# Patch embedding, LSTM and top-2 mixture-of-experts tower

A Trainium2 kernel in raw Bass, and a series of changes to it. Each change is traced through the code, then its result is given.

The kernel projects image patches to 64 of the 65 tokens per image, runs a normalised LSTM with a residual into `h1`, and routes every token to two of 16 experts. Rows go through the DRAM buffer `sent` into 80 expert tiles, and the results are scattered to `back`. Five engine programs run side by side and are ordered by hand-placed semaphores: `slots_a` drives the token phase and `slots_b` the expert phase. At the end `sp` loads `back` in 13 steps of `CT` = 5 tokens into the four buffers `bk[q]`, `dve` adds the two gated expert rows of each token to `h1`, and `sp` stores the step to `out`. `bk_in`, `add_a`, `add_b` and `out_done` order that last loop.

## The inputs

The reference program's inputs, by name, type and shape:

~~~text
x: float32 [128, 3, 224, 224]
L0_tok_W: float32 [128, 2352]
L0_tok_b: float32 [128]
L0_tok_class_token: float32 [1, 128]
L0_tok_pos_embed: float32 [65, 128]
L0_attn_W_ih: float32 [512, 128]
L0_attn_W_hh: float32 [512, 128]
L0_attn_b_ih: float32 [512]
L0_attn_b_hh: float32 [512]
L0_ffn_router_w: float32 [16, 128]
L0_ffn_router_b: float32 [16]
L0_ffn_w1: float32 [16, 512, 128]
L0_ffn_b1: float32 [16, 512]
L0_ffn_w2: float32 [16, 128, 512]
L0_ffn_b2: float32 [16, 128]
~~~

## The kernel

This version passes the check below. Parts that the changes do not touch are left out, as marked.

~~~python
from contextlib import ExitStack
import numpy as np
import concourse.bass as bass
from concourse import mybir
P = 128
B, C, IMG, GRID, HID = 128, 3, 224, 8, 128
PATCH = IMG // GRID
IN_D = C * PATCH * PATCH
T = GRID * GRID + 1
KC = IN_D // P
KREST = IN_D - KC * P
KBIAS = 64
KS = 8
E, FF = 16, 512
FC = FF // P
TOKENS = T * B
HALVES = 2
ROWS = HALVES * P
CAP = TOKENS + ROWS
TILES_B = (2 * TOKENS - E) // ROWS + E
ROW = HID + 2
EPS = 1e-5
W_SCALE = 1024.0
G_SCALE = 256.0
E_SCALE = 256.0
PIECE = 256
PIECES = E * 2 * FF // PIECE
UG = 8
SIZES = [8] * 5 + [4] * 5 + [3, 2]
NX = 4
NPOS = 4
NP = 24
NO_ROW = float(1 << 20)
CT = 5
NO = 8
C_ID, C_TRI, C_ONE, C_IOTA, C_EBASE, C_TOK, C_BSC, C_POW, C_J = np.cumsum([0, P, P, P, UG * E, E, T, 4, 1]).tolist()
C_END = C_J + 1
def constants():
    c = np.zeros((P, C_END), np.float32)
    c[:, C_ID:C_TRI] = np.eye(P)
    c[:, C_TRI:C_ONE] = np.triu(np.ones((P, P)), 1)
    c[:, C_ONE:C_IOTA] = 1.0
    c[:, C_IOTA:C_EBASE] = np.tile(np.arange(E) - E, UG)
    c[:, C_EBASE:C_TOK] = np.arange(E) * CAP
    c[:, C_TOK:C_BSC] = 2 * (T * np.arange(P)[:, None] + np.arange(T))
    c[:, C_POW] = -0.5
    c[:, C_BSC:C_POW] = [0.5, 0.5, 1.0, 0.5]
    c[:, C_J] = ROWS * np.arange(P)
    return c
def tower(nc, x, w, w_rest, cls, pos, w_ih, w_hh, b_ih, b_hh, rw, rb, we, b1, b2, const, out):
    F32, F16, I32 = mybir.dt.float32, mybir.dt.float16, mybir.dt.int32
    ALU, ACT, AX = mybir.AluOpType, mybir.ActivationFunctionType, mybir.AxisListType
    ctx = ExitStack()
    with ctx:
        def sb(name, shape, dt=F32):
            return ctx.enter_context(nc.sbuf_tensor(name, shape, dt))
        def sem(name):
            return ctx.enter_context(nc.semaphore(name))
        sent = nc.dram_tensor("sent", [E * CAP + ROWS, ROW], F32, kind="Internal").ap()
        back = nc.dram_tensor("back", [2 * TOKENS, HID], F32, kind="Internal").ap()
        cst = sb("cst", [P, C_END])
        tri16 = sb("tri16", [P, P], F16)
        ones16 = sb("ones16", [P, P], F16)
        patches = sb("patches", [P, NX, KC + 1, P])
        xraw = [patches[:, i] for i in range(NX)]
        xhi = [sb(f"xhi{i}", [P, KS, P], F16) for i in range(2)]
        xlo = [sb(f"xlo{i}", [P, KS, P], F16) for i in range(2)]
        ws = sb("ws", [P, KC + 1 - KS, HID])
        whi = sb("whi", [P, KS, HID], F16)
        wlo = sb("wlo", [P, KS, HID], F16)
        posr = sb("posr", [P, NPOS, HID])
        lbias = sb("lbias", [HID, 3, 4])
        rws = sb("rws", [HID, E])
        rbs = sb("rbs", [P, UG, E])
        ex_hi = sb("ex_hi", [P, E, 2, FF], F16)
        ex_lo = sb("ex_lo", [P, E, 2, FF], F16)
        ex_raw = sb("ex_raw", [P, 4, PIECE])
        late = ex_lo[:, E // 2:E, :, :].rearrange("p e m f -> p (e m f)").bitcast(F32)
        ws_raw = late[:, 0:KS * HID].rearrange("p (a b) -> p a b", a=KS)
        wih = late[:, KS * HID:(KS + 4) * HID].rearrange("p (a b) -> p a b", a=4)
        whh = late[:, (KS + 4) * HID:(KS + 8) * HID].rearrange("p (a b) -> p a b", a=4)
        b1s = sb("b1s", [P, E * FC])
        h0 = sb("h0", [P, 4, HID])
        stats = sb("stats", [P, 2, 6])
        mv = sb("mv", [P, 2, 2])
        veps = sb("veps", [P, 2])
        rstd = sb("rstd", [P, 2])
        shift2 = sb("shift2", [P, 2])
        xn = sb("xn", [P, 2, HID])
        xT_hi = sb("xT_hi", [HID, 2, B], F16)
        xT_lo = sb("xT_lo", [HID, 2, B], F16)
        wih_hi = sb("wih_hi", [HID, 4, HID], F16)
        wih_lo = sb("wih_lo", [HID, 4, HID], F16)
        whh_hi = sb("whh_hi", [HID, 4, HID], F16)
        whh_lo = sb("whh_lo", [HID, 4, HID], F16)
        gate = sb("gate", [HID, 5, B])
        GATE_AT = (1, 0, 4, 2)
# ... lines 98 to 100 left out
        h2 = sb("h2", [HID, 2, B])
        h2_hi = sb("h2_hi", [HID, 2, B], F16)
        h2_lo = sb("h2_lo", [HID, 2, B], F16)
        h1 = sb("h1", [P, T, HID])
        ynT = sb("ynT", [HID, 2, B])
        pay = sb("pay", [P, NP, ROW])
# ... lines 107 to 112 left out
        own = sb("own", [P, 2, UG, E])
        mask16 = sb("mask16", [P, UG, E], F16)
        rank = sb("rank", [P, UG, E])
        second = sb("second", [P, UG])
        gates = sb("gates", [P, 2, T])
        total = sb("total", [P, T])
        tag = sb("tag", [P, T, 2])
# ... lines 120 to 130 left out
        def part(words):
            used[0] += words
            return arena[:, used[0] - words:used[0]]
# ... lines 134 to 136 left out
        yo = [part(HALVES * HID).rearrange("p (a h) -> p a h", a=HALVES) for _ in range(NO)]
        xTs = [part(ROWS).bitcast(F16) for _ in range(2)]
        hhi = [part(FC * ROWS // 2).bitcast(F16) for _ in range(4)]
        hlo = [part(FC * ROWS // 2).bitcast(F16) for _ in range(4)]
        b2r = part(4 * HID).rearrange("p (a h) -> p a h", a=4)
        bk = [patches[:, i, 0:2 * CT, :] for i in range(NX)]
        bank = [ctx.enter_context(nc.psum_tensor(f"bank{i}", [P, 512], F32)) for i in range(8)]
        ps_tok = bank[0:2]
# ... lines 145 to 147 left out
        def ps_logits(a, b):
            return ps_logit[:, a * E:b * E]
        ps_in = [b[:, 0:ROWS] for b in bank[6:8]]
        def ps_up(n, half):
            return bank[2 + 2 * (n % 2) + half]
# ... lines 153 to 157 left out
        setup_dve = sem("setup_dve")
        x_in = [sem(f"x_in{i}") for i in range(NX)]
        pos_in = [sem(f"pos_in{i}") for i in range(NPOS)]
        hi_done, lo_done, tok_done = sem("hi_done"), sem("lo_done"), sem("tok_done")
# ... lines 162 to 166 left out
        cab_done, c_done = sem("cab_done"), sem("c_done")
        tc_done, h_hi_done, h_done, h_lo_done = sem("tc_done"), sem("h_hi_done"), sem("h_done"), sem("h_lo_done")
        h_ps, h1_done = sem("h_ps"), sem("h1_done")
        yn_done = sem("yn_done")
        yT_ps, yT_done = sem("yT_ps"), sem("yT_done")
        logit_ps = sem("logit_ps")
        r_logits, r_dve, r_rank = sem("r_logits"), sem("r_dve"), sem("r_rank")
        ids_done = sem("ids_done")
        sent_done = [sem(f"sent_done{i}") for i in range(NP)]
        ex_in = [sem(f"ex_in{i}") for i in range(4)]
        ex_hi_done, ex_lo_done = sem("ex_hi_done"), sem("ex_lo_done")
        plan, plan_diagonals = sem("plan"), sem("plan_diagonals")
        plan_ps, plan_done = sem("plan_ps"), sem("plan_done")
        pad_rows = sem("pad_rows")
        pads_sp, pads_act = sem("pads_sp"), sem("pads_act")
        xt_in = [sem(f"xt_in{i}") for i in range(4)]
        b2_in = [sem(f"b2_in{i}") for i in range(4)]
        in_ps, in_hi, in_done = sem("in_ps"), sem("in_hi"), sem("in_done")
        up_ps, gelu_done, hhi_done, hlo_done = sem("up_ps"), sem("gelu_done"), sem("hhi_done"), sem("hlo_done")
        down_ps, y_done = sem("down_ps"), sem("y_done")
        tagged, dst_done = sem("tagged"), sem("dst_done")
        y_out = [sem(f"y_out{i}") for i in range(NO)]
        bk_in = [sem(f"bk_in{i}") for i in range(NX)]
        under, exp_done, gate_done = sem("under"), sem("exp_done"), sem("gate_done")
        add_a, add_b = sem("add_a"), sem("add_b")
        out_done = sem("out_done")
        N_FIRST, N_CONST = 6, 3
        R_MASK, R = 12, 16
        GROUPS = len(SIZES)
        STARTS = np.cumsum([0] + SIZES).tolist()
        LAST_SLOT = T - 1 + 6
        def slots_a(eng, step, last=LAST_SLOT):
            for n in range(-5, last + 1):
                step(n)
        def slots_b(eng, step):
            for n in range(-3, TILES_B + 3):
                step(n)
        def place(t):
            g = max(i for i in range(GROUPS) if STARTS[i] <= t)
            return g, t - STARTS[g]
        def quick(g):
            return SIZES[g] < UG
        def starting(g):
            return STARTS[g + 1] - 1 + 3
        def ready(g):
            return starting(g) + (2 if quick(g) else 4)
        def send_slots():
            slots, n, room = {}, 0, 0
            for t in range(T):
                first = ready(place(t)[0]) + 1
                if first > n:
                    n, room = first, 1
                if room == 0:
                    n, room = n + 1, (2 if n % 2 else 1) if t >= STARTS[4] else 1
                slots.setdefault(n, []).append(t)
                room -= 1
            return slots
        def through(eng, s, t):
            eng.wait_ge(s, (t + 1))
        def norms(n):
            there = [k for k, t in ((0, n + 2), (1, n - 1)) if 0 <= t <= T - 1]
            return slice(there[0], there[-1] + 1) if there else None
        def normed(n):
            return (n + 3)
        def rows_of(region, row):
            return region[bass.ds(row, ROWS), :].rearrange("(p a) w -> p a w", a=HALVES)
        def rows_sent(eng, t):
            eng.wait_ge(sent_done[t % NP], (t // NP + 1) * 32)
        def patches_in(eng, t):
            eng.wait_ge(x_in[(t - 1) % NX], ((t - 1) // NX + 1) * 32)
        block = ctx.enter_context(nc.Block())
        @block.sync
        def _(sp):
            def load_patches(t):
                q = (t - 1) % NX
                row = (t - 1) * IN_D
                sp.dma_start(xraw[q][:, 0:KC, :],
                             x[bass.ds(row, KC * P), :].rearrange("(p c) b -> p c b", c=KC)
                             ).then_inc(x_in[q], 16)
                sp.dma_start(xraw[q][0:KREST, KC, :], x[bass.ds(row + KC * P, KREST), :]
                             ).then_inc(x_in[q], 16)
# ... lines 248 to 253 left out
            def step(n):
                t = n + 6
                if 2 <= t <= T - 1:
                    if t <= NX:
                        sp.wait_ge(ones_in, t)
                    else:
                        sp.wait_ge(tok_done, (t - NX))
                        sp.wait_ge(lo_done, (t - NX))
                    load_patches(t)
                t = n + 4
# ... lines 264 to 286 left out
            sp.wait_ge(plan_done, 1)
            def step_b(n):
                j = n + 3
                if 0 <= j <= TILES_B - 1:
                    if j >= 4:
                        through(sp, in_ps, j - 4)
                        through(sp, dst_done, j - 4)
                    row = sp.value_load(tabi[0:1, 1, bass.ds(j, 1)], min_val=0, max_val=E * CAP)
                    sp.dma_start(xt[j % 4], rows_of(sent, row)).then_inc(xt_in[j % 4], 16)
                j = n + 1
                if 0 <= j <= TILES_B - 1:
                    if j >= 4:
                        through(sp, y_done, j - 4)
                    e = sp.value_load(tabi[0:1, 0, bass.ds(j, 1)], min_val=0, max_val=E - 1)
                    sp.dma_start(b2r[:, j % 4, :],
                                 b2[bass.ds(e, 1), :].rearrange("a h -> (a h)").partition_broadcast(P)
                                 ).then_inc(b2_in[j % 4], 16)
            slots_b(sp, step_b)
            for q in range(NO):
                sp.wait_ge(y_out[q], 16 * HALVES * len(range(q, TILES_B, NO)))
            steps = T // CT
            def load(m):
                q = m % NX
                if m >= NX:
                    sp.wait_ge(add_b, (m - NX + 1) * CT)
                sp.dma_start(bk[q], back.rearrange("(b r) h -> b r h", r=2 * T)
                             [:, m * 2 * CT:(m + 1) * 2 * CT, :]).then_inc(bk_in[q], 16)
            for m in range(NX):
                load(m)
            for m in range(steps):
                sp.wait_ge(add_b, (m + 1) * CT)
                sp.dma_start(out[:, m * CT:(m + 1) * CT, :], h1[:, m * CT:(m + 1) * CT, :]).then_inc(out_done, 16)
                if m + NX < steps:
                    load(m + NX)
            sp.wait_ge(out_done, 16 * steps)
        @block.scalar
        def _(act):
            act.dma_start(ws[:, 0:KC - KS, :], w[:, KS:KC, :]).then_inc(w_in, 16)
            act.dma_start(ws[0:KBIAS + 1, KC - KS, :], w_rest).then_inc(w_in, 16)
            act.dma_start(ws_raw, w[:, 0:KS, :]).then_inc(ws_in, 16)
            act.wait_ge(setup_dve, 1)
            act.activation(tc[:, 0:1], c2[:, 0:1], ACT.Tanh)
            act.wait_ge(w_in, 32)
            act.activation(ws[:, 0:KC - KS, :], ws[:, 0:KC - KS, :], ACT.Copy, scale=W_SCALE)
            act.activation(ws[0:KBIAS + 1, KC - KS, :], ws[0:KBIAS + 1, KC - KS, :], ACT.Copy,
                           scale=W_SCALE).then_inc(setup_act, 1)
            act.wait_ge(ws_in, 16)
            act.activation(whi[:, :, :], ws_raw, ACT.Copy, scale=W_SCALE).then_inc(setup_act, 1)
            def split(t, a, b):
                q, r = (t - 1) % NX, (t - 1) % 2
                return act.activation(xhi[r][:, a:b, :], xraw[q][:, a:b, :], ACT.Copy)
            def recurrent_weights():
                act.wait_ge(first_in, 16 * N_FIRST)
                act.activation(wih_hi[:, :, :], wih, ACT.Copy, scale=G_SCALE)
                act.activation(whh_hi[:, :, :], whh, ACT.Copy, scale=0.5 * G_SCALE)
                act.activation(tri16[:, :], cst[:, C_TRI:C_ONE], ACT.Copy)
                act.activation(ones16[:, :], cst[:, C_ONE:C_IOTA], ACT.Copy).then_inc(setup_act, 1)
            def step(n):
                if 0 <= n <= T - 1:
# ... lines 346 to 348 left out
                    for g in range(4):
                        last = act.activation(gate[:, GATE_AT[g], :], ps_gate[n % 2][:, g * B:(g + 1) * B], ACT.Tanh,
                                              bias=lbias[:, 2, g:g + 1],
                                              scale=(1.0 if g == 2 else 0.5) / G_SCALE)
                    last.then_inc(gates_done, 1)
                t = n - 2
                if 0 <= t <= T - 1:
# ... lines 356 to 366 left out
                if 0 <= n <= T - 1:
                    through(act, c_done, n)
                    act.activation(tc[:, :], c2, ACT.Tanh, scale=0.5).then_inc(tc_done, 1)
                if halved:
                    split(t, KS // 2, KS).then_inc(hi_done, 1)
# ... lines 372 to 374 left out
                if 0 <= t <= T - 1:
                    through(act, shift_done, t)
                    if t >= NP:
                        rows_sent(act, t - NP)
                    act.activation(pay[:, t % NP, 0:HID], h1[:, t, :], ACT.Identity, bias=shift2[:, t % 2:t % 2 + 1],
                                   scale=rstd[:, 1:2]).then_inc(yn_done, 1)
                t = n + 2
                if 0 <= t <= T - 1:
# ... lines 383 to 386 left out
                if 0 <= n <= PIECES - 1:
                    act.wait_ge(ex_in[n % 4], (n // 4 + 1) * 16)
                    flat_hi = ex_hi[:, :, :, :].rearrange("p e m f -> p (e m f)")
                    piece = ex_raw[:, n % 4, :]
                    act.activation(flat_hi[:, bass.ds(n * PIECE, PIECE)], piece, ACT.Copy, scale=E_SCALE)
                    act.activation(piece, piece, ACT.Copy, scale=E_SCALE).then_inc(ex_hi_done, 1)
            slots_a(act, step)
            act.activation(tc[:, 0:1], tc[:, 0:1], ACT.Gelu)
# ... lines 395 to 400 left out
            def gelu(n, half, e):
                act.wait_ge(up_ps, 2 * n + half + 1)
                up = ps_up(n, half)
                for i in range(2):
                    cols = slice(i * ROWS, (i + 1) * ROWS)
                    last = act.activation(up[:, cols], up[:, cols], ACT.Gelu,
                                          bias=b1s[:, bass.ds(e * FC + 2 * half + i, 1)], scale=1.0 / E_SCALE)
                last.then_inc(gelu_done, 1)
            def round_off(n, half):
                act.wait_ge(gelu_done, 2 * n + half + 1)
                if n >= 4:
                    through(act, down_ps, n - 4)
                act.activation(hhi[n % 4][:, half * 512:(half + 1) * 512], ps_up(n, half)[:, :],
                               ACT.Copy).then_inc(hhi_done, 1)
            def step_b(n):
                if 0 <= n <= TILES_B - 1:
                    e = act.value_load(tabi[0:1, 0, n:n + 1], min_val=0, max_val=E - 1)
                    gelu(n, 0, e)
                if 0 <= n - 1 <= TILES_B - 1:
                    round_off(n - 1, 1)
                if 0 <= n <= TILES_B - 1:
                    gelu(n, 1, e)
                    round_off(n, 0)
            slots_b(act, step_b)
            act.wait_ge(under, 2)
            act.activation(lg[:, :, :], lg[:, :, :], ACT.Exp)
            act.activation(top[:, 1, :], top[:, 1, :], ACT.Exp).then_inc(exp_done, 1)
        @block.vector
        def _(dve):
            for q in range(NX):
                dve.memset(xraw[q][KBIAS // 2:KBIAS, KC, :], 0.0)
                dve.memset(xraw[q][KBIAS:KBIAS + 1, KC, :], 1.0).then_inc(ones_in, 1)
            dve.memset(c2, 0.0)
            dve.memset(h2_hi[:, 1, :], 0.0)
            dve.memset(h2_lo[:, 1, :], 0.0)
            dve.memset(pad[:, :, :], 0.0).then_inc(setup_dve, 1)
            dve.wait_ge(setup_dve, 1)
            dve.memset(pad[:, :, HID:HID + 1], NO_ROW)
            dve.wait_ge(setup_act, 2)
            dve.scalar_tensor_tensor(wlo[:, :, :].rearrange("p a b -> p (a b)"), ws_raw.rearrange("p a b -> p (a b)"),
                                     W_SCALE, whi[:, :, :].rearrange("p a b -> p (a b)"), ALU.mult,
                                     ALU.subtract).then_inc(setup_dve, 1)
            def constants_in():
                dve.wait_ge(first_in, 16 * N_FIRST)
                dve.tensor_copy(count[:, :], cst[:, C_EBASE:C_TOK])
                dve.tensor_copy(tag[:, :, 0], cst[:, C_TOK:C_BSC])
                dve.tensor_tensor(lbias[:, 2, :], lbias[:, 0, :], lbias[:, 1, :], ALU.add).then_inc(setup_dve, 1)
                dve.wait_ge(setup_dve, 3)
                dve.tensor_tensor(lbias[:, 2, :], lbias[:, 2, :], cst[:, C_BSC:C_POW], ALU.mult).then_inc(setup_dve, 1)
                dve.wait_ge(setup_act, 3)
                dve.scalar_tensor_tensor(wih_lo[:, :, :].rearrange("p a b -> p (a b)"),
                                         wih.rearrange("p a b -> p (a b)"), G_SCALE,
                                         wih_hi[:, :, :].rearrange("p a b -> p (a b)"), ALU.mult,
                                         ALU.subtract).then_inc(setup_dve, 1)
                dve.scalar_tensor_tensor(whh_lo[:, :, :].rearrange("p a b -> p (a b)"),
                                         whh.rearrange("p a b -> p (a b)"), 0.5 * G_SCALE,
                                         whh_hi[:, :, :].rearrange("p a b -> p (a b)"), ALU.mult,
                                         ALU.subtract).then_inc(setup_dve, 1)
            def step(n):
# ... lines 460 to 469 left out
                if pre:
                    src0 = h0[:, t0 % 4, :]
                    dve.wait_ge(pos_in[t0 % NPOS], (t0 // NPOS + 1) * 16)
                    if t0 == 0:
                        dve.wait_ge(first_in, 16 * N_FIRST)
                        dve.tensor_tensor(src0, h0[:, 3, :], posr[:, 0, :], ALU.mult).then_inc(h0_done, 1)
                    else:
                        dve.wait_ge(tok_done, t0)
                        dve.scalar_tensor_tensor(src0, ps_tok[t0 % 2][:, 0:HID], 1.0 / W_SCALE,
                                                 posr[:, t0 % NPOS, :], ALU.mult, ALU.mult).then_inc(h0_done, 1)
                if post:
                    through(dve, h_ps, t1)
                    src1 = h1[:, t1, :]
                    dve.scalar_tensor_tensor(src1, ps_h[:, 0:P], 0.5, h0[:, t1 % 4, :], ALU.mult,
                                             ALU.add).then_inc(h1_done, 1)
                if pre:
                    through(dve, h0_done, t0)
# ... lines 487 to 497 left out
                if both:
                    ins.then_inc(moments, 1)
                    dve.wait_ge(moments, normed(n))
                    dve.tensor_scalar(veps[:, both], mv[:, both, 1], EPS, None, ALU.add).then_inc(veps_done, 1)
                if 0 <= n <= T - 1:
                    through(dve, gates_done, n)
                    dve.scalar_tensor_tensor(cab[:, :, :], gate[:, 0:2, :], 1.0, gate[:, 3:5, :], ALU.add,
                                             ALU.mult).then_inc(cab_done, 1)
                    through(dve, cab_done, n)
                    dve.scalar_tensor_tensor(c2, cab[:, 0, :], 0.5, cab[:, 1, :], ALU.mult, ALU.add).then_inc(c_done, 1)
                if both:
                    dve.wait_ge(rstd_done, normed(n))
                if post:
                    dve.scalar_tensor_tensor(shift2[:, t1 % 2:t1 % 2 + 1], mv[:, 1, 0:1], -1.0, rstd[:, 1:2], ALU.mult,
                                             ALU.mult).then_inc(shift_done, 1)
                if pre:
                    if t0 >= 2:
                        through(dve, xT_ps, t0 - 2)
                    dve.tensor_scalar(xn[:, t0 % 2, :], src0, mv[:, 0, 0:1], rstd[:, 0:1], ALU.subtract,
                                      ALU.mult).then_inc(xn_done, 1)
                if 0 <= n <= T - 1:
                    through(dve, tc_done, n)
                    dve.scalar_tensor_tensor(h2_hi[:, n % 2, :], gate[:, 2, :], 1.0, tc[:, :], ALU.add,
                                             ALU.mult).then_inc(h_hi_done, 1)
                    dve.scalar_tensor_tensor(h2[:, n % 2, :], gate[:, 2, :], 1.0, tc[:, :], ALU.add,
                                             ALU.mult).then_inc(h_done, 1)
                    through(dve, h_hi_done, n)
                    through(dve, h_done, n)
# ... lines 526 to 545 left out
            class Group:
                def __init__(self, g, t0, m, count):
                    self.g, self.m, self.count = g, m, count
                    self.L = lg[:, t0:t0 + m, :]
                    self.D, self.K, self.L2, self.iota = (
                        a[:, 0:m, :] for a in (below, cand, rest, cst[:, C_IOTA:C_EBASE].rearrange(
                            "p (t e) -> p t e", e=E)))
                    self.OH = [oh[:, k, 0:m, :] for k in range(2)]
                    self.most = [top[:, k, t0:t0 + m] for k in range(2)]
                    self.which = (tag[:, t0:t0 + m, 1], second[:, 0:m])
                def by(self, ins):
                    ins.then_inc(r_dve, 1)
                    self.count += 1
                def seen(self):
                    dve.wait_ge(r_dve, self.g * R + self.count)
                def wide(self, row):
                    return row.unsqueeze(2).to_broadcast([P, self.m, E])
                def find(self, k, q):
                    self.by(dve.tensor_reduce(self.most[k], q, AX.X, ALU.max))
                    self.seen()
                    self.by(dve.tensor_tensor(self.D, q, self.wide(self.most[k]), ALU.subtract))
                    self.seen()
                    self.by(dve.scalar_tensor_tensor(lines(self.K), lines(self.D), 0.0, lines(self.iota),
                                                     ALU.is_ge, ALU.mult))
                def mask(self, k):
                    self.by(dve.tensor_reduce(self.which[k], self.K, AX.X, ALU.min))
                    self.seen()
                    self.by(dve.tensor_tensor(self.OH[k], self.iota, self.wide(self.which[k]), ALU.is_equal))
                    self.seen()
            def lines(a):
                return a.rearrange("p t e -> p (t e)")
            def route_logits(g, t0, m):
                dve.wait_ge(logit_ps, (t0 + m))
                if g == 0:
                    dve.wait_ge(const_in, 16 * N_CONST)
                dve.tensor_tensor(lg[:, t0:t0 + m, :], ps_logits(0, m).rearrange("p (t e) -> p t e", e=E),
                                  rbs[:, 0:m, :], ALU.add).then_inc(r_logits, 1)
            def route_first(g, t0, m):
                r = Group(g, t0, m, 0)
                through(dve, r_logits, g)
                if g >= 1:
                    r.seen()
                r.find(0, r.L)
            def route_first_mask(g, t0, m):
                r = Group(g, t0, m, 3)
                r.seen()
                r.mask(0)
                r.by(dve.scalar_tensor_tensor(lines(r.L2), lines(r.OH[0]), -1e30, lines(r.L), ALU.mult, ALU.add))
            def route_second(g, t0, m):
                r = Group(g, t0, m, 6)
                r.seen()
                r.find(1, r.L2)
            def route_second_mask(g, t0, m):
                r = Group(g, t0, m, 9)
                r.seen()
                r.mask(1)
                r.by(dve.tensor_tensor(mask16[:, 0:m, :], r.OH[0], r.OH[1], ALU.add))
                assert r.count == R_MASK
# ... lines 604 to 618 left out
            done = [0]
            def by(ins):
                ins.then_inc(plan, 1)
                done[0] += 1
            def seen():
                dve.wait_ge(plan, done[0])
# ... lines 625 to 653 left out
            for k, column in enumerate((expert, tab1[:, 2:3])):
                dve.tensor_scalar(diagonals[:, k, :], cst[:, C_ID:C_ID + TILES_B], column, None,
                                  ALU.mult).then_inc(plan_diagonals, 1)
            dve.wait_ge(plan_ps, 1)
            by(dve.tensor_copy(tabj[:, :, :].rearrange("p a j -> p (a j)"), ps_rank[:, 0:2 * TILES_B]))
            seen()
            by(dve.tensor_scalar(tabi[:, 0, :], tabj[0:1, 0, :], float(E - 1), None, ALU.min))
            by(dve.scalar_tensor_tensor(tabj[0:1, 1, :], tabj[0:1, 0, :], float(CAP), tabj[0:1, 1, :], ALU.mult,
                                        ALU.add))
            seen()
            dve.tensor_scalar(tabi[:, 1, :], tabj[0:1, 1, :], float(E * CAP), None, ALU.min).then_inc(plan_done, 1)
            dve.tensor_scalar(tabj[:, 0, :], tabj[:, 0, :], float(E - 1), -float(E), ALU.min,
                              ALU.add).then_inc(plan_done, 1)
            dve.wait_ge(plan_done, 2)
            def remainder(n, half):
                dve.wait_ge(hhi_done, 2 * n + half + 1)
                cols = slice(half * 512, (half + 1) * 512)
                dve.tensor_tensor(hlo[n % 4][:, cols], ps_up(n, half)[:, :], hhi[n % 4][:, cols],
                                  ALU.subtract).then_inc(hlo_done, 1)
            def step_b(n):
# ... lines 674 to 680 left out
                if 0 <= j <= TILES_B - 1:
# ... lines 682 to 685 left out
                    dve.scalar_tensor_tensor(yo[j % NO], ps_down[j % 2][:, 0:HALVES * HID].rearrange(
                                                 "p (a h) -> p a h", a=HALVES), 1.0 / E_SCALE,
                                             b2r[:, j % 4, :].unsqueeze(1).to_broadcast([P, HALVES, HID]), ALU.mult,
                                             ALU.add).then_inc(y_done, 1)
                j = n + 1
                if 0 <= j <= TILES_B - 1:
# ... lines 692 to 697 left out
                if 0 <= n <= TILES_B - 1:
                    dve.wait_ge(xt_in[n % 4], (n // 4 + 1) * 16)
                    if n >= NO:
                        dve.wait_ge(y_out[n % NO], n // NO * 16 * HALVES)
                    dve.scalar_tensor_tensor(dsti[n % NO], xt[n % 4][:, :, HID + 1], tabj[:, 0, n:n + 1],
                                             xt[n % 4][:, :, HID], ALU.not_equal, ALU.add).then_inc(dst_done, 1)
                if 0 <= j <= TILES_B - 1:
                    remainder(j, 1)
                if n == TILES_B // 2:
                    below_most()
            def below_most():
                dve.tensor_tensor(lg[:, :, :], lg[:, :, :], top[:, 0, :].unsqueeze(2).to_broadcast([P, T, E]),
                                  ALU.subtract).then_inc(under, 1)
                dve.tensor_tensor(top[:, 1, :], top[:, 1, :], top[:, 0, :], ALU.subtract).then_inc(under, 1)
            slots_b(dve, step_b)
            dve.wait_ge(exp_done, 1)
            dve.tensor_reduce(total[:, :], lg[:, :, :], AX.X, ALU.add).then_inc(gate_done, 1)
            dve.wait_ge(gate_done, 1)
            dve.reciprocal(gates[:, 0, :], total[:, :]).then_inc(gate_done, 1)
            dve.wait_ge(gate_done, 2)
            dve.tensor_tensor(gates[:, 1, :], top[:, 1, :], gates[:, 0, :], ALU.mult).then_inc(gate_done, 1)
            dve.wait_ge(gate_done, 3)
            for m in range(T // CT):
                q = m % NX
                dve.wait_ge(bk_in[q], 16 * (m // NX + 1))
                for k, s in ((0, add_a), (1, add_b)):
                    for i in range(CT):
                        t = m * CT + i
                        if k == 1:
                            dve.wait_ge(add_a, t + 1)
                        dve.scalar_tensor_tensor(h1[:, t, :], bk[q][:, 2 * i + k, :], gates[:, k, t:t + 1],
                                                 h1[:, t, :], ALU.mult, ALU.add).then_inc(s, 1)
        @block.gpsimd
        def _(pool):
            sends = send_slots()
            def step(n):
                piece = n - 1
                if 0 <= piece <= PIECES - 1:
                    through(pool, ex_hi_done, piece)
                    flat_hi = ex_hi[:, :, :, :].rearrange("p e m f -> p (e m f)")
                    flat_lo = ex_lo[:, :, :, :].rearrange("p e m f -> p (e m f)")
                    here = bass.ds(piece * PIECE, PIECE)
                    pool.tensor_tensor(flat_lo[:, here], ex_raw[:, piece % 4, :], flat_hi[:, here],
                                       ALU.subtract).then_inc(ex_lo_done, 1)
                both = norms(n)
                if both:
                    pool.wait_ge(veps_done, normed(n))
                    if n - 1 >= 1:
                        through(pool, yn_done, n - 2)
                    pool.tensor_tensor(rstd[:, both], veps[:, both],
                                       cst[:, C_POW:C_POW + 1].to_broadcast([P, both.stop - both.start]),
                                       ALU.pow).then_inc(rstd_done, 1)
                for g in range(GROUPS):
                    if ready(g) + 1 == n:
                        pool.wait_ge(r_dve, (g + 1) * R)
                        if g >= 4:
                            for k in range(STARTS[g - 4], STARTS[g - 3]):
                                rows_sent(pool, k)
                        m, a = SIZES[g], STARTS[g] % NP
                        pool.tensor_copy(slot_own[:, g % 4, :, 0:m], slotf[:, :, 0:m]).then_inc(ids_done, 1)
                        for k in range(STARTS[g], STARTS[g + 1]):
                            if k >= NP:
                                rows_sent(pool, k - NP)
                        pool.tensor_copy(pay[:, a:a + m, HID:ROW], tag[:, STARTS[g]:STARTS[g + 1], :]
                                         ).then_inc(tagged, 1)
                for t in sends.get(n, ()):
                    g, col = place(t)
                    pool.wait_ge(ids_done, (g + 1))
                    through(pool, tagged, g)
                    through(pool, yn_done, t)
                    for k in range(2):
                        pool.indirect_dma_start(
                            sent, bass.IndirectOffsetOnAxis(ap=slot_own[:, g % 4, k, col:col + 1], axis=0),
                            pay[:, t % NP, :], None, bounds_check=E * CAP - 1, oob_is_err=False
                        ).then_inc(sent_done[t % NP], 16)
            slots_a(pool, step, max(sends))
            pool.wait_ge(plan_done, 1)
            for n in range(TILES_B):
                through(pool, dst_done, n)
                through(pool, y_done, n)
                for k in range(HALVES):
                    pool.indirect_dma_start(back, bass.IndirectOffsetOnAxis(ap=dsti[n % NO][:, k:k + 1], axis=0),
                                            yo[n % NO][:, k, :], None, bounds_check=2 * TOKENS - 1,
                                            oob_is_err=False).then_inc(y_out[n % NO], 16)
        @block.tensor
        def _(pe):
            pe.wait_ge(setup_act, 1)
            ident = cst[:, C_ID:C_TRI]
            def project(t, a, b):
                bank_of, q, r = ps_tok[t % 2][:, 0:HID], (t - 1) % NX, (t - 1) % 2
                for c in range(a, b):
                    if c < KS:
                        parts = [(l[r][:, c, :], w_[:, c, :]) for l, w_ in ((xhi, whi), (xhi, wlo), (xlo, whi))]
                    else:
                        rows = slice(0, P if c < KC else KBIAS + 1)
                        parts = [(xraw[q][rows, c, :], ws[rows, c - KS, :])]
                    for k, (l, w_) in enumerate(parts):
                        last = pe.matmul(bank_of, l, w_, start=(c == KS and k == 0), stop=(c == KS - 1 and k == 2))
                return last
            def step(n):
                if 0 <= n <= T - 1:
# ... lines 799 to 807 left out
                    for g in range(4):
                        last = pe.matmul(here[:, g * B:(g + 1) * B], whh_hi[:, g, :], h2_lo[:, (n - 1) % 2, :],
                                         start=False, stop=True, skip_group_check=True)
                    last.then_inc(gates_ps, 1)
                t = n - 1
                if 0 <= t <= T - 1:
# ... lines 814 to 834 left out
                for g in range(GROUPS):
                    if ready(g) == n:
# ... lines 837 to 840 left out
                        for k in range(1, m + 1):
                            last = pe.matmul(ps_rank[:, k * E:(m + 1) * E], ones16[:, :], mask16[:, 0:m + 1 - k, :],
                                             start=False, stop=(k == m), skip_group_check=True)
                        last.then_inc(r_rank, 1)
                t = n + 3
                if 1 <= t <= T - 1:
# ... lines 847 to 885 left out
            def step_b(n):
                j = n + 1
                if 0 <= j <= TILES_B - 1:
# ... lines 889 to 891 left out
                    for a in range(HALVES):
                        last = pe.transpose(ps_in[j % 2][:, a * P:(a + 1) * P], xt[j % 4][:, a, 0:HID], ident)
                    last.then_inc(in_ps, 1)
                if 0 <= n <= TILES_B - 1:
                    pe.reg_load(expert[n % 4], tabi[0:1, 0, n:n + 1])
# ... lines 897 to 899 left out
                    for half in range(2):
                        if n >= 2:
                            pe.wait_ge(hlo_done, 2 * (n - 2) + half + 1)
                        for i in range(2):
                            c = 2 * half + i
                            for k, (w_, r) in enumerate(((ex_hi, x_hi), (ex_hi, x_lo), (ex_lo, x_hi))):
                                w1 = w_[:, bass.ds(e, 1), 0, c * P:(c + 1) * P].rearrange("p a f -> p (a f)")
                                last = pe.matmul(ps_up(n, half)[:, i * ROWS:(i + 1) * ROWS], w1, r,
                                                 start=(k == 0), stop=(k == 2))
                        last.then_inc(up_ps, 1)
                j = n - 2
                if 0 <= j <= TILES_B - 1:
# ... lines 912 to 915 left out
                    for c in range(FC):
                        for k, (h_, w_) in enumerate(((hhi, ex_hi), (hlo, ex_hi), (hhi, ex_lo))):
                            w2 = w_[:, bass.ds(e, 1), 1, c * HID:(c + 1) * HID].rearrange("p a f -> p (a f)")
                            for a in range(HALVES):
                                h = h_[j % 4][:, c * ROWS + a * P:c * ROWS + (a + 1) * P]
                                last = pe.matmul(ps_down[j % 2][:, a * HID:(a + 1) * HID], h, w2,
                                                 start=(c == 0 and k == 0 and a == 0), stop=(c == FC - 1 and k == 2),
                                                 skip_group_check=True)
                    last.then_inc(down_ps, 1)
            slots_b(pe, step_b)
def kernel(**inputs):
# ... lines 927 to 929 left out
    def whole(v):
        return np.ascontiguousarray(v)
# ... lines 932 to 954 left out
    args = {k: nc.dram_tensor(f"in_{k}", list(v.shape), mybir.dt.from_np(v.dtype), kind="ExternalInput").ap()
            for k, v in arrays.items()}
    out = nc.dram_tensor("out_tower", [B, T, HID], mybir.dt.float32, kind="ExternalOutput").ap()
# ... lines 958 to 961 left out
~~~

## The check

Each version is built for the chip and then run in the instruction-level simulator with its race detector on. The run must end, and the outputs must be finite and agree with the reference within bounds. A version can fail by a data race (a PSUM bank conflict among them), a semaphore race, a deadlock, NaN or inf, wrong values, a read of memory that it has not written, or a refusal by the build. The simulator fills memory that was never written with NaN and refuses most reads of bytes that still belong to an earlier tile.

## Change 1, to the kernel above

~~~diff
--- before.py
+++ after.py
@@ -188,7 +188,7 @@
         y_out = [sem(f"y_out{i}") for i in range(NO)]
         bk_in = [sem(f"bk_in{i}") for i in range(NX)]
         under, exp_done, gate_done = sem("under"), sem("exp_done"), sem("gate_done")
-        add_a, add_b = sem("add_a"), sem("add_b")
+        add_a, add_b, scaled_second = sem("add_a"), sem("add_b"), sem("scaled_second")
         out_done = sem("out_done")
         N_FIRST, N_CONST = 6, 3
         R_MASK, R = 12, 16
@@ -308,13 +308,13 @@
             def load(m):
                 q = m % NX
                 if m >= NX:
-                    sp.wait_ge(add_b, (m - NX + 1) * CT)
+                    through(sp, add_b, m - NX)
                 sp.dma_start(bk[q], back.rearrange("(b r) h -> b r h", r=2 * T)
                              [:, m * 2 * CT:(m + 1) * 2 * CT, :]).then_inc(bk_in[q], 16)
             for m in range(NX):
                 load(m)
             for m in range(steps):
-                sp.wait_ge(add_b, (m + 1) * CT)
+                through(sp, add_b, m)
                 sp.dma_start(out[:, m * CT:(m + 1) * CT, :], h1[:, m * CT:(m + 1) * CT, :]).then_inc(out_done, 16)
                 if m + NX < steps:
                     load(m + NX)
@@ -425,6 +425,16 @@
             act.wait_ge(under, 2)
             act.activation(lg[:, :, :], lg[:, :, :], ACT.Exp)
             act.activation(top[:, 1, :], top[:, 1, :], ACT.Exp).then_inc(exp_done, 1)
+            for m in range(T // CT):
+                q = m % NX
+                act.wait_ge(bk_in[q], 16 * (m // NX + 1))
+                if m == 0:
+                    act.wait_ge(gate_done, 3)
+                for i in range(CT):
+                    t = m * CT + i
+                    last = act.activation(bk[q][:, 2 * i + 1, :], bk[q][:, 2 * i + 1, :], ACT.Identity,
+                                          scale=gates[:, 1, t:t + 1])
+                last.then_inc(scaled_second, 1)
         @block.vector
         def _(dve):
             for q in range(NX):
@@ -720,13 +730,16 @@
             for m in range(T // CT):
                 q = m % NX
                 dve.wait_ge(bk_in[q], 16 * (m // NX + 1))
-                for k, s in ((0, add_a), (1, add_b)):
-                    for i in range(CT):
-                        t = m * CT + i
-                        if k == 1:
-                            dve.wait_ge(add_a, t + 1)
-                        dve.scalar_tensor_tensor(h1[:, t, :], bk[q][:, 2 * i + k, :], gates[:, k, t:t + 1],
-                                                 h1[:, t, :], ALU.mult, ALU.add).then_inc(s, 1)
+                for i in range(CT):
+                    t = m * CT + i
+                    ins = dve.scalar_tensor_tensor(h1[:, t, :], bk[q][:, 2 * i, :], gates[:, 0, t:t + 1],
+                                                   h1[:, t, :], ALU.mult, ALU.add)
+                ins.then_inc(add_a, 1)
+                through(dve, add_a, m)
+                through(dve, scaled_second, m)
+                here = h1[:, m * CT:(m + 1) * CT, :]
+                dve.tensor_tensor(here, here, bk[q].rearrange("p (i k) h -> p i k h", k=2)[:, :, 1, :],
+                                  ALU.add).then_inc(add_b, 1)
         @block.gpsimd
         def _(pool):
             sends = send_slots()
~~~

The change has `act` scale the second-choice rows of `bk[q]` in place, and `dve` add them to `h1` in one instruction per step, with `add_a` and `add_b` now counted per step. Two things are to be checked: whether single increments of `add_a` and `scaled_second` cover all `CT` writes that the final add reads, and whether `load` refills `bk[q]` only after both engines finish with it.

In each step `dve` issues five `scalar_tensor_tensor` instructions that write five rows of `h1`, and only the fifth carries `ins.then_inc(add_a, 1)`. `act` issues five activations on the odd rows of `bk[q]`, and only the fifth carries `last.then_inc(scaled_second, 1)`. The Trainium skill's page "PSUM — Partial Sum Buffer" states that both queues are strict FIFO and that an engine instruction's increment fires on its completion. One increment per step thus covers five writes, and the final add waits for `m + 1` of each. `act.wait_ge(gate_done, 3)` meets three increments that `dve` makes after `exp_done`, which `act` has already raised, so no circle forms.

`add_b` rises once per step, on the final `tensor_tensor`. That add follows both waits, so the even-row reads, the scaling and the odd-row reads all lie behind it. `load(m + NX)` asks for `add_b` at `m + 1`, so the refill comes after both engines, and `bk_in[q]` rises again only after both have passed their earlier waits. Thirteen increments meet a highest wait of 13.

Verdict: it passes the check.

Result: the version passed the check.

## Change 2, to the kernel above

~~~diff
--- before.py
+++ after.py
@@ -308,7 +308,7 @@
             def load(m):
                 q = m % NX
                 if m >= NX:
-                    sp.wait_ge(add_b, (m - NX + 1) * CT)
+                    through(sp, add_b, m - NX)
                 sp.dma_start(bk[q], back.rearrange("(b r) h -> b r h", r=2 * T)
                              [:, m * 2 * CT:(m + 1) * 2 * CT, :]).then_inc(bk_in[q], 16)
             for m in range(NX):
~~~

The change makes `load(m)` wait for `add_b` to reach `m - NX + 1` instead of `(m - NX + 1) * CT`, while `dve` still increments `add_b` once per token. Two things are to be checked: whether each refill of `bk[q]` is issued only after `dve` has finished its reads for step `m - NX`, and whether `bk_in[q]` rises again only after `dve` has passed its earlier wait.

The first four calls of `load` have `m < NX` and skip the wait. Every later call is `load(m + NX)` at the end of an iteration of the store loop, and that iteration opened with `sp.wait_ge(add_b, (m + 1) * CT)` on the same engine. `load(4)` now asks for 1, but `sp` has already waited for 5; `load(12)` asks for 9 after a wait for 45. `add_b` rises on the five `k == 1` adds of a step, and each of them follows `dve.wait_ge(add_a, t + 1)`, the completion of its `k == 0` partner. At `(m + 1) * CT` all ten reads of `bk[q]` are over, so the refill overwrites nothing in use.

`dve` waits for `bk_in[q]` at the top of step `m`, ahead of the adds that raise `add_b`. For `q` = 0 the loads 0, 4, 8 and 12 bring the semaphore to 16, 32, 48 and 64, and the waits ask for the same four values. Each further 16 comes from a refill issued after `dve` has left the earlier step, so no count arrives early.

Verdict: it passes the check.

Result: the version passed the check.

## Change 3, to the kernel above

~~~diff
--- before.py
+++ after.py
@@ -314,7 +314,7 @@
             for m in range(NX):
                 load(m)
             for m in range(steps):
-                sp.wait_ge(add_b, (m + 1) * CT)
+                through(sp, add_b, m)
                 sp.dma_start(out[:, m * CT:(m + 1) * CT, :], h1[:, m * CT:(m + 1) * CT, :]).then_inc(out_done, 16)
                 if m + NX < steps:
                     load(m + NX)
~~~

The change makes the store loop on `sp` wait for `add_b` to reach `m + 1` instead of `(m + 1) * CT` before it sends step `m` of `h1` to `out`. Two things are to be checked: whether all `CT` rows of `h1` in that step are final when the store reads them, and whether `load(m + NX)` still follows the last read of `bk[q]`.

In step `m` the `dve` loop first runs five `k == 0` adds that raise `add_a`, then five `k == 1` adds that each update one row `h1[:, t, :]` and raise `add_b` by 1. A whole step therefore adds 5 to `add_b`. The store on `sp` reads `h1[:, m * CT:(m + 1) * CT, :]`, all five rows. With `through(sp, add_b, m)` the first store is released at `add_b` = 1, when only row 0 has its second term. Rows 1 to 4 are still to be rewritten, and nothing orders those writes against the store: the `k == 1` add on row 1 writes `h1` while the DMA may be reading it.

`load(m + NX)` keeps its own wait, which comes to `(m + 1) * CT`: `load(4)` asks for 5, after all ten reads of `bk[0]`. The refill place holds, but it stands behind the store on `sp` and so cannot protect it. Step 1 fares no better: its wait for 2 is already met by those 5 increments, all from step 0. The unordered read of `h1` is met in step 0.

Verdict: it fails with a data race.

Result: the version failed with a data race.

~~~text
RaceCondition: Single-core race (core 0)
READ(h1) without proper synchronization with prior op WRITE(h1) which is DVE instruction #1783, but this READ is only synchronized with DVE instructions through #1782. The current op is SDMA packets on HWDGE queue of SP (qSPDynamicHW) engines 0,1,2,3,4,5,6,7,8,9,10,11,12,13,14,15 (#438 on engine 0).
Prior Instruction I-12333 : DVE TensorScalarPtr wait:S[add_a]>=2 out=[dt.float32@h1_set+128:[[8320, 128], [1, 128]]] in=[dt.float32@patches_set+384:[[9728, 128], [1, 128]], dt.float32@gates_set+66:[[130, 128], [1, 1]], dt.float32@h1_set+128:[[8320, 128], [1, 128]]] op0=AluOpType.mult reverse0=False op1=AluOpType.add reverse1=False apply_transpose=False is_tensor_scalar_addr=False is_scalar_tensor_tensor=True is_tensor_tensor_scan=False negate_second_output=False  update:S[add_b]++1
[cut]
~~~
